# A change to a kernel

A Trainium2 kernel in Tile. Each change is traced through the code before it is run; then its result is given, and at the end why.

## The inputs

From the reference program:

~~~python
kernel_name = 'mk_prb_d2_jaxref_r8_9703f1'
~~~

The reference program's inputs, by name, type and shape:

~~~text
L0_attn_x: float32 [4, 256, 512]
L0_attn_Wq_d: float32 [512, 12]
L0_attn_bq_d: float32 [12]
L0_attn_W_qk: float32 [12, 128]
L0_attn_b_qk: float32 [128]
L0_attn_Wkv_d: float32 [512, 4]
L0_attn_bkv_d: float32 [4]
L0_attn_Wv_u: float32 [4, 512]
L0_attn_bv_u: float32 [512]
L0_attn_Wo: float32 [512, 512]
L0_attn_bo: float32 [512]
L0_ffn_W_gate: float16 [1792, 512]
L0_ffn_W_up: float16 [1792, 512]
L0_ffn_W_down: float16 [512, 1792]
L1_attn_in_proj_w: float32 [512, 2048]
L1_attn_conv_w: float32 [1024, 4]
L1_attn_conv_b: float32 [1024]
L1_attn_x_proj_w: float32 [64, 1024]
L1_attn_dt_proj_w: float32 [1024, 32]
L1_attn_dt_bias: float32 [1024]
L1_attn_A_log: float32 [1024, 16]
L1_attn_D_param: float32 [1024]
L1_attn_out_proj_w: float32 [512, 1024]
L1_attn_dt_ln_w: float32 [32]
L1_attn_B_ln_w: float32 [16]
L1_attn_C_ln_w: float32 [16]
L1_ffn_base_W: float32 [512, 512]
L1_ffn_router_W: float32 [8, 512]
L1_ffn_lora_A: float32 [8, 512, 16]
L1_ffn_lora_B: float32 [8, 16, 512]
~~~

## The kernel

This version passes the check below. Parts that the changes do not touch are left out, as marked.

~~~python
from contextlib import ExitStack
import concourse.bass as bass
import concourse.tile as tile
from concourse import mybir
from concourse._compat import with_exitstack
F16 = mybir.dt.float16
F32 = mybir.dt.float32
F32R = mybir.dt.float32r
AF = mybir.ActivationFunctionType
ALU = mybir.AluOpType
AX = mybir.AxisListType
PSUM = bass.MemoryType.PSUM
DRAM = bass.MemoryType.DRAM
P = 128
B, S, D = 4, 256, 512
T = B * S
NTB = T // P
HC = D // P
NH, KVL, QL = 32, 4, 12
M = 1792
MC = M // P
DIN, NST, KC, RK = 1024, 16, 4, 32
DC = DIN // P
NE, LR = 8, 16
NG = 4
NB = P // NG
LN_EPS = 1e-5
RMS_EPS = 1e-6
C_ID, C_REP, C_MK, C_MQ, C_REV, C_BLK, C_END = 0, 128, 256, 260, 264, 280, 344
V_CW, V_CB, V_DB, V_AL, V_D, V_END = 0, 4, 5, 6, 22, 23
# ... lines 31 to 55 left out
):
    nc = tc.nc
    mm = nc.tensor.matmul
    ctx.enter_context(tc.manual_schedule())
    keep = ctx.enter_context(tc.tile_pool(name="keep", bufs=1))
    x = keep.tile([P, NTB, D], F32, name="x")
    cst = keep.tile([P, C_END], F32, name="cst")
    def load_block(tb, eng):
        eng.dma_start(x[:, tb, :], x_d[tb * P : (tb + 1) * P, :])
    load_block(0, nc.scalar)
    nc.sync.dma_start(cst, cst_d)
    load_block(1, nc.scalar)
    load_block(2, nc.sync)
    load_block(3, nc.sync)
    ident = cst[:, C_ID : C_ID + P]
    rep = cst[:, C_REP : C_REP + P]
    eps = keep.tile([P, 3], F32, name="eps")
    nc.vector.memset(eps[:, 0:1], LN_EPS)
    nc.vector.memset(eps[:, 1:2], RMS_EPS)
    nc.vector.memset(eps[:, 2:3], -1.0)
    l0 = ctx.enter_context(ExitStack())
    psmm = ctx.enter_context(tc.tile_pool(name="psmm", bufs=3, space=PSUM))
    ps0 = ExitStack()
    pssc = ps0.enter_context(tc.tile_pool(name="pssc", bufs=2, space=PSUM))
    psav = ps0.enter_context(tc.tile_pool(name="psav", bufs=1, space=PSUM))
    att = ExitStack()
    ap1 = att.enter_context(tc.tile_pool(name="att", bufs=1, side="right"))
    wlat = ap1.tile([P, HC, 40], F32, name="wlat")
    nc.sync.dma_start(wlat[:, :, 0:32], wlat_d[:, :, 0:32])
    nc.sync.dma_start(wlat[:, :, 32:40], wlat_d[:, :, QL : QL + 8])
    wqk = ap1.tile([QL, 1 + 2 * P], F32, name="wqk")
    nc.sync.dma_start(wqk, wqk_d)
    blat = ap1.tile([P, 3], F32, name="blat")
    nc.sync.dma_start(blat, blat_d)
    mat = l0.enter_context(tc.tile_pool(name="mat", bufs=1))
    m_att = mat.tile([P, 2, D], F32, name="m_att")
    live = {}
    fold = ExitStack()
    make = fold.enter_context(tc.tile_pool(name="fold", bufs=1))
    bo = mat.tile([1, D + P], F32, name="bo")
    idh = ident.rearrange("p (g h r) -> p g h r", g=4, h=4)
    zq = make.tile([P, 4, 4 + P], F32, name="zq")
    nc.gpsimd.memset(zq, 0.0)
    zs = make.tile([40, 4, P], F32, name="zs")
    nc.gpsimd.memset(zs, 0.0)
    zz = make.tile([40, S], F32, name="zz")
    nc.gpsimd.memset(zz, 0.0)
    selq = ap1.tile([P, 4, 4 + P], F32R, name="selq")
    selk = ap1.tile([40, 4, P], F32R, name="selk")
    ks = ap1.tile([40, S], F32R, name="ks")
    mask = ap1.tile([P, 8], F32, name="mask")
    zk = ap1.tile([P, NTB, 56], F32, name="zk")
    nc.gpsimd.memset(zk, 0.0)
    mpl2 = []
    for i in range(2):
        t = ap1.tile([P, 2, 4, 32], F32, name=f"mpl{i}")
        nc.gpsimd.memset(t, 0.0)
        mpl2.append(t)
    def selections():
        zh = zq[:, :, 4:].rearrange("p g (h r) -> p g h r", h=4)
        for r in (0, 8):
            nc.gpsimd.tensor_copy(zh[:, :, :, r : r + 4], idh[:, :, :, 0:4])
        nc.gpsimd.tensor_copy(selq, zq)
        for h4 in range(4):
            for k in range(2):
                nc.gpsimd.tensor_copy(
                    zs[32 * k : 32 * k + 8, h4, 32 * h4 + 8 * k : 32 * h4 + 8 * k + 8].rearrange(
                        "p (a r) -> p a r", a=2
                    ),
                    ident[32 * k : 32 * k + 8, 32 * k : 32 * k + 4].unsqueeze(1)
                    .to_broadcast([8, 2, 4]),
                )
            nc.gpsimd.tensor_copy(
                zs[0:8, h4, 32 * h4 + 16 : 32 * h4 + 24], ident[0:8, 4:5].to_broadcast([8, 8])
            )
        nc.gpsimd.tensor_copy(selk, zs)
        nc.gpsimd.tensor_copy(ks, zz)
    def masks():
        nc.vector.tensor_reduce(
            mask, ident.rearrange("p (h r) -> p r h", h=4)[:, 16:24, :], AX.X, ALU.add
        )
        nc.vector.tensor_scalar_mul(mask, mask, -1.0)
    def fold_load():
        live["wvt"] = ffn.tile([P, 4, P], F32, tag="g", name="wvt", bufs=2)
        nc.sync.dma_start(live["wvt"], wvt_d)
        live["wo"] = ap1.tile([P, 4, D], F32, tag="pe", name="wo", bufs=2)
        nc.sync.dma_start(live["wo"], wo_d)
        nc.sync.dma_start(bo, bo_d)
    def fold_att(hf):
        wvt, wo = live["wvt"], live["wo"]
        pm = psmm.tile([P, D], F32, tag="mm", name="pm")
        for c in range(2):
            mm(pm, lhsT=wvt[:, 2 * hf + c, :], rhs=wo[:, 2 * hf + c, :],
               start=(c == 0), stop=(c == 1 and hf == 1))
        if hf == 0:
            mm(pm, lhsT=bo[:, D : D + P], rhs=bo[:, 0:D], start=False, stop=True)
        nc.scalar.copy(m_att[:, hf, :], pm)
    tok = {}
    def ln_begin(th):
        tok[th] = (
            ap1.tile([P, HC, 512], F32, tag="pe", name="xnT", bufs=2),
            tuple(ffn.tile([P, HC, 512], F32R, tag=f"x{n}", name=f"x{n}") for n in ("hi", "lo")),
            ap1.tile([P, 4, 2], F32, tag="ln_mv", name="mv"),
            ap1.tile([P, 4], F32, tag="ln_rs", name="rs"),
        )
    def ln_stats(th, i):
        mv = tok[th][2]
        st = ap1.tile([P, 6], F32, tag="ln_st", name="st", bufs=2)
        nc.vector.bn_stats(st, x[:, 4 * th + i, :])
        nc.vector.bn_aggr(mv[:, i, :], st)
    def ln_root(th, i, n):
        mv, rs = tok[th][2:]
        nc.scalar.activation(rs[:, i : i + n], mv[:, i : i + n, 1], AF.Sqrt, bias=eps[:, 0:1])
    def ln_scale(th, i, n):
        mv, rs = tok[th][2:]
        nc.vector.reciprocal(rs[:, i : i + n], rs[:, i : i + n])
        for k in range(i, i + n):
            xn = ap1.tile([P, D], F32, tag="ln_xn", name="xn", bufs=2)
            nc.vector.tensor_scalar(
                xn, x[:, 4 * th + k, :], mv[:, k, 0:1], rs[:, k : k + 1], ALU.subtract, ALU.mult
            )
            tok[th, k] = xn
    def ln_turn(th, i):
        xnT, (hi, lo) = tok[th][:2]
        pt = psmm.tile([P, HC, P], F32, tag="mm", name="pt")
        for hc in range(HC):
            nc.tensor.transpose(pt[:, hc, :], tok[th, i][:, hc * P : (hc + 1) * P], ident)
        w = slice(i * P, (i + 1) * P)
        nc.scalar.copy(hi[:, :, w], pt)
        nc.scalar.copy(xnT[:, :, w], pt)
        tok[th, i] = pt
    def ln_rest(th, i):
        hi, lo = tok[th][1]
        w = slice(i * P, (i + 1) * P)
        nc.vector.tensor_tensor(lo[:, :, w], tok[th, i], hi[:, :, w].bitcast(F32), ALU.subtract)
    qs, kms = {}, {}
    def latents(b):
        xnT = tok[b // 2][0][:, :, b % 2 * S : (b % 2 + 1) * S]
        pl = psmm.tile([P, 2, S], F32, tag="mm", name="pl")
        for hc in range(HC):
            mm(pl[:40, 0, :], lhsT=wlat[:, hc, :], rhs=xnT[:, hc, :],
               start=(hc == 0), stop=(hc == HC - 1))
        kT = ap1.tile([8, S], F32, tag="kT", name="kT")
        nc.scalar.activation(kT, pl[32:40, 0, :], AF.Identity, bias=blat[32:40, 2:3])
        nc.scalar.copy(ks[0:8, :], kT)
        nc.vector.tensor_tensor(ks[32:40, :], kT, ks[0:8, :].bitcast(F32), ALU.subtract)
        cq = ap1.tile([P, 512], F32, tag="rd", name="cq")[:QL, 0:S]
# ... lines 203 to 205 left out
        km = ap1.tile([P, 4, S], F32R, tag="km", name="km", bufs=2)
        for h in range(2):
            p = psmm.tile([P, 2, S], F32, tag="mm", name="pkm")
            for i in range(2):
                mm(p[:, i, :], lhsT=selk[:, 2 * h + i, :], rhs=ks, start=True, stop=True)
            (nc.scalar.copy if h else nc.vector.tensor_copy)(km[:, 2 * h : 2 * h + 2, :], p)
        kms[b] = km
        yield
        pq = psmm.tile([P, 2, S], F32, tag="mm", name="pq")
        q8 = ap1.tile([P, 2, S], F32, tag="q8", name="q8")
        for hf in range(2):
            mm(pq[:, hf, :], lhsT=wqk[:, 1 + hf * P : 1 + (hf + 1) * P], rhs=cq,
               start=True, stop=True)
        for hf in range(2):
            nc.vector.tensor_scalar(
                q8[:, hf, :], pq[:, hf, :], blat[:, hf : hf + 1], 1.0 / KVL**0.5,
                ALU.add, ALU.mult,
            )
        part = [ap1.tile([P, 2, S], F32R, tag=f"q{n}", name=f"q{n}") for n in ("hi", "lo")]
        nc.scalar.copy(part[0], q8)
        nc.vector.tensor_tensor(part[1], q8, part[0].bitcast(F32), ALU.subtract)
        yield
        pz = psmm.tile([P, 2, 8], F32, tag="mm", name="pz")
# ... lines 229 to 232 left out
        qg = ap1.tile([P, 4, 2, S], F32R, tag="qg", name="qg", bufs=2)
        qs[b] = qg
        for gq in range(4):
            p = psmm.tile([P, 2, S], F32, tag="mm", name="pqg")
            for hf in range(2):
                for k in range(2):
                    mm(p[:, hf, :], lhsT=selq[:, gq, 4 - 4 * k : 4 - 4 * k + P],
                       rhs=part[k][:, hf, :], start=(k == 0), stop=(k == 1))
            (nc.scalar.copy if gq % 2 else nc.vector.tensor_copy)(qg[:, gq], p)
            yield
    def scores_max(b, j):
        gq, hf, qb = j // 4, j // 2 % 2, j % 2
        sc = pssc.tile([P, 2, 512], F32, tag="sc", name="sc")
        for hp in range(2):
            mm(sc[:, hp, :], lhsT=qs[b][:, gq, hf, qb * P : (qb + 1) * P],
               rhs=kms[b][:, 2 * hp : 2 * hp + 2, :], start=True, stop=True)
        nc.vector.tensor_reduce(
            mpl2[b % 2][:, qb, :, 16 + 2 * gq + hf].rearrange("p (a i) -> p a i", a=2),
            sc.rearrange("p a (i k) -> p a i k", i=2), AX.X, ALU.max,
        )
    def put_max(b):
        pm = psmm.tile([P, S], F32, tag="mm", name="pmT")
# ... lines 255 to 267 left out
    def attend(b, k, t):
        c, h4 = k // 4, k % 4
        if t == 0:
            pes[b, k] = ap1.tile([P, 4, 512], F32, tag="pe", name="pe", bufs=2)
        sc = pssc.tile([P, 2, 512], F32, tag="sc", name="scT")
        for j in range(2):
            mm(sc[:, j, :], lhsT=kms[b][:, h4, c * P : (c + 1) * P], rhs=qs[b][:, 2 * t + j],
               start=True, stop=True)
        nc.scalar.activation(pes[b, k][:, 2 * t : 2 * t + 2, :], sc, AF.Exp)
    def weigh(b, k):
        c, h4 = k // 4, k % 4
        if k == 0:
            avs[b] = psav.tile([P, 2, S], F32, tag="av", name="av")
        for gq in range(4):
            mm(avs[b][32 * gq : 32 * gq + 32].rearrange("p a b -> p (a b)"),
               lhsT=zk[:, 2 * b + c, 24 - 8 * h4 : 56 - 8 * h4], rhs=pes[b, k][:, gq, :],
               start=(c == 0 and h4 == 0), stop=(c == 1 and h4 == 3))
    def normalize(b, ff):
        o8 = ap1.tile([P, 2, S], F32, tag="q8", name="o8")
        nc.scalar.copy(o8, avs[b])
        go(ff, 3)
        pd = psmm.tile([P, 2, S], F32, tag="mm", name="pden")
        mm(pd.rearrange("p a b -> p (a b)"), lhsT=rep, rhs=o8.rearrange("p a b -> p (a b)"),
           start=True, stop=True)
        rd = ap1.tile([P, 2, S], F32, tag="rd", name="rd")
# ... lines 293 to 302 left out
    NW = 2 * MC
    def load_w(i):
        if i < 2 * NW:
            t = ffn.tile([P, HC, P], F32R, tag="wgu", name="wgu", bufs=5)
            nc.gpsimd.dma_start(t, wgu_d[i % NW // 2, :, i % 2])
            wgus[i] = t
    def gate_up(th):
        hi, lo = hids[th]
        xs = tok[th][1]
        for m in range(MC):
            for k in range(2):
# ... lines 314 to 317 left out
                ps = psmm.tile([P, 512], F32, tag="mm", name="pg" if k == 0 else "pu")
# ... lines 319 to 324 left out
                if k == 0:
                    g = ffn.tile([P, 512], F32, tag="g", name="g", bufs=2)
# ... lines 327 to 333 left out
    def down(th, i):
        tb = 4 * th + i
        po = psmm.tile([P, D], F32, tag="mm", name="po")
# ... lines 337 to 340 left out
        for m in range(MC):
            for j in range(2):
                mm(po, lhsT=hids[th][j][:, m, i * P : (i + 1) * P], rhs=wd[:, m, :],
                   start=False, stop=(m == MC - 1 and j == 1))
            if m < MC - 1 or th:
                yield
        nc.vector.tensor_tensor(x[:, tb, :], x[:, tb, :], po, ALU.add)
        yield
    def go(gen, n=1000):
        for _ in range(n):
            if next(gen, 1) == 1:
                break
    def hidden(th):
        o8ns[th] = hid.tile([P, 2, 512], F32, tag="o8n", name="o8n")
        hids[th] = tuple(
            hid.tile([P, MC, 512], F32R, tag=f"h{n}", name=f"h{n}") for n in ("hi", "lo")
        )
    def attention(b, ff, after, first, step, side=()):
# ... lines 359 to 380 left out
    ffn = att.enter_context(tc.tile_pool(name="ffn", bufs=1, side="right"))
# ... lines 382 to 403 left out
    hid = l0.enter_context(tc.tile_pool(name="hid", bufs=1))
    wd = hid.tile([P, MC, D], F32R, name="wd")
# ... lines 406 to 412 left out
    for j in range(16):
        scores_max(0, j)
        if j in (4, 8):
            fold_att(j // 8)
            go(ff, 1)
        else:
            go(ff, 2 if j % 3 else 1)
        if j % 2 == 1:
            go(second, 1)
    go(second)
    attention(0, ff, True, 8, 4)
    attention(1, ff, False, 8, 2, [(ln_begin, 1)] + [(ln_stats, 1, i) for i in range(4)]
              + [(ln_root, 1, 0, 4), (ln_scale, 1, 0, 2)])
# ... lines 426 to 447 left out
    ff = gate_up(1)
    attention(2, ff, True, 10, 4)
    attention(3, ff, False, 10, 4)
    go(ff)
    att.close()
    ps0.close()
    w1 = ctx.enter_context(tc.tile_pool(name="w1", bufs=1, side="right"))
    psx = ctx.enter_context(tc.tile_pool(name="psx", bufs=1, space=PSUM))
    psy = ctx.enter_context(tc.tile_pool(name="psy", bufs=1, space=PSUM))
    psb = ctx.enter_context(tc.tile_pool(name="psb", bufs=1, space=PSUM))
    scr = ctx.enter_context(tc.tile_pool(name="scr", bufs=4, space=DRAM))
    HALF = DC // 2
    NP = DC // 2
    NU = NST // NG
    PER = DC * NU
    xns, xcs, nrms, dts, szs, crows = {}, {}, {}, {}, {}, {}
    def weights(d, c0):
        t = w1.tile([P, 2, HC, P], F32, tag="w_in", name="w_in", bufs=3)
        nc.sync.dma_start(t, d[:, c0 : c0 + 2])
        return t
    w_of = {}
    w_of["x", 0, 0] = weights(inx_d, 0)
    vec = w1.tile([P, DC, V_END], F32, name="vec")
    nc.sync.dma_start(vec, vec_d)
    w_of["x", 0, 1] = weights(inx_d, 2)
    xpw = w1.tile([P, DC, 64], F32, name="xpw")
    nc.sync.dma_start(xpw, xp_d)
    lnw = w1.tile([64, 1], F32, name="lnw")
    nc.sync.dma_start(lnw, lnw_d)
    dtw = w1.tile([RK, DIN], F32, name="dtw")
    nc.sync.dma_start(dtw, dtw_d)
    w_of["x", 0, 2] = weights(inx_d, 4)
    al = w1.tile([P, DC, NG, NST], F32, tag="u", name="al")
    for n in range(NG):
        for k in range(NG):
            nc.sync.dma_start(
                al[n * NB : (n + 1) * NB, :, k, :],
                vec_d[k * NB : (k + 1) * NB, :, V_AL : V_AL + NST],
            )
    aneg = w1.tile([P, DC, NG, NU], F32, name="aneg")
    stack = w1.tile([P, NB], F32, name="stack")
    bcsel = w1.tile([64, 2, NU, P], F32, name="bcsel")
    nc.vector.tensor_copy(
        bcsel.rearrange("p k g (n j) -> p (k g n) j", n=NG),
        ident[0:64, RK : RK + 2 * NST].unsqueeze(2).to_broadcast([64, 2 * NST, NB]),
    )
    nc.vector.tensor_reduce(stack, ident.rearrange("p (n j) -> p j n", n=NG), AX.X, ALU.add)
    dgs = w1.tile([P, DC, P], F32, name="dgs")
    pads = []
    for i in range(2):
        t = w1.tile([P, 2, KC - 1 + S], F32, name=f"pad{i}")
        nc.gpsimd.memset(t[:, :, 0 : KC - 1], 0.0)
        pads.append(t)
    decay = []
    def decay_tile(pool):
        t = pool.tile([P, NG, S], F32, name=f"decay{len(decay)}")
        nc.gpsimd.memset(t[:, :, 0:1], 0.0)
        decay.append(t)
    decay_tile(w1)
    ysum = psy.tile([P, S], F32, name="ysum")
    brow = [psb.tile([P, 2, S], F32, name=f"brow{i}") for i in range(2)]
    def odd(b):
        return act if b % 2 else w1
    def exp_set():
        nc.scalar.preload_act_table_set("natural_log_exp_and_others")
    def inv_root(out, v, e):
        nc.scalar.activation(out, v, AF.Ln, bias=e)
        nc.scalar.activation(out, out, AF.Exp, scale=-0.5)
    def norm_stats(b):
        mv = w1.tile([P, 2, 2], F32, tag="mv1", name="mv1", bufs=2)
        for i in range(2):
            st = w1.tile([P, 6], F32, tag="st1", name="st1", bufs=2)
            nc.vector.bn_stats(st, x[:, 2 * b + i, :])
            nc.vector.bn_aggr(mv[:, i, :], st)
        rs = w1.tile([P, 2], F32, tag="rsn", name="rsn", bufs=2)
        inv_root(rs, mv[:, :, 1], eps[:, 0:1])
        live["ln", b] = mv, rs
    def norm_scale(b):
        mv, rs = live["ln", b]
        sh = w1.tile([P, 2], F32, tag="sh1", name="sh1", bufs=2)
        nc.vector.scalar_tensor_tensor(sh, mv[:, :, 0], -1.0, rs, ALU.mult, ALU.mult)
        out = []
        for i in range(2):
            t = w1.tile([P, D], F32, tag="xnt", name="xnt", bufs=2)
            nc.scalar.activation(t, x[:, 2 * b + i, :], AF.Identity, bias=sh[:, i : i + 1],
                                 scale=rs[:, i : i + 1])
            out.append(t)
        live["xnt", b] = out
    def norm_turn(b, i):
        pt = psmm.tile([P, HC, P], F32, tag="mm", name="pt")
        for hc in range(HC):
            nc.tensor.transpose(pt[:, hc, :], live["xnt", b][i][:, hc * P : (hc + 1) * P], ident)
        live["pt", b, i] = pt
    def norm_copy(b, i):
        if i == 0:
            xns[b] = odd(b).tile([P, HC, S], F32, tag="xn1T", name="xn1T")
        nc.scalar.copy(xns[b][:, :, i * P : (i + 1) * P], live["pt", b, i])
    def px_mm(b, p, i):
        if i == 0:
            live["px", b, p] = psmm.tile([P, 2, S], F32, tag="mm", name="px")
        w, px = w_of["x", b, p], live["px", b, p]
        for hc in range(HC):
            mm(px[:, i, :], lhsT=w[:, i, hc, :], rhs=xns[b][:, hc, :],
               start=(hc == 0), stop=(hc == HC - 1))
    def conv_in(b, p):
        px = live["px", b, p]
        if p == 0:
            xcs[b] = (act if b % 3 else w1).tile([P, DC, S], F32, tag=f"xc{b % 3}", name="xc")
        nc.scalar.copy(pads[p % 2][:, :, KC - 1 :], px)
        for i in range(2):
            v = vec[:, 2 * p + i, :]
            nc.scalar.activation(xcs[b][:, 2 * p + 1, :] if i else px[:, 0, :], px[:, i, :],
                                 AF.Identity, bias=v[:, V_CB : V_CB + 1],
                                 scale=v[:, V_CW + KC - 1 : V_CW + KC])
        tp = w1.tile([P, KC - 1, S], F32, tag="tap", name="tap")
        for k in range(KC - 1):
            nc.scalar.activation(tp[:, k, :], pads[p % 2][:, 1, k : k + S], AF.Identity,
                                 scale=vec[:, 2 * p + 1, V_CW + k : V_CW + k + 1])
        live["tap"] = tp
    def conv_taps(b, p):
        px, c = live["px", b, p], 2 * p
        for k in range(KC - 1):
            nc.vector.scalar_tensor_tensor(
                px[:, 0, :] if k < KC - 2 else xcs[b][:, c, :], pads[p % 2][:, 0, k : k + S],
                vec[:, c, V_CW + k : V_CW + k + 1], px[:, 0, :], ALU.mult, ALU.add,
            )
        xc = xcs[b][:, c + 1, :]
        for k in range(KC - 1):
            nc.gpsimd.tensor_tensor(xc, xc, live["tap"][:, k, :], ALU.add)
    def conv_silu(b, z=None):
        nc.scalar.activation(xcs[b], xcs[b], AF.Silu)
        if z is not None:
            gate_silu(*z)
        else:
            exp_set()
    def pp_mm(b, h):
        if h == 0:
            live["pp"] = psmm.tile([P, 2, S], F32, tag="mm", name="pp")
        for c in range(h * HALF, (h + 1) * HALF):
            mm(live["pp"][:64, 0, :], lhsT=xpw[:, c, :], rhs=xcs[b][:, c, :],
               start=(c == 0), stop=(c == DC - 1))
    def pp_square(b):
        pp = live["pp"]
        sq = w1.tile([64, S], F32, tag="sq", name="sq")
        nc.scalar.activation(sq, pp[:64, 0, :], AF.Square)
        mm(pp[:64, 1, :], lhsT=cst[:64, C_BLK : C_BLK + 64], rhs=sq, start=True, stop=True)
        live["rs"] = w1.tile([64, S], F32, tag="sq", name="rs1")
        inv_root(live["rs"], pp[:64, 1, :], eps[:64, 1:2])
    def pp_norm(b):
        rs = live["rs"]
        nrms[b] = w1.tile([64, S], F32, tag="nrm", name="nrm")
        nc.vector.scalar_tensor_tensor(
            nrms[b], live["pp"][:64, 0, :], lnw[:, 0:1], rs, ALU.mult, ALU.mult
        )
    def b_rows(b, i):
        for g in (2 * i, 2 * i + 1):
            mm(brow[i][:, g % 2, :], lhsT=bcsel[:, 0, g, :], rhs=nrms[b], start=True, stop=True)
    def c_rows(b, i):
        pc = psmm.tile([P, 2, S], F32, tag="mm", name="pcr")
        for j in range(2):
            mm(pc[:, j, :], lhsT=bcsel[:, 1, 2 * i + j, :], rhs=nrms[b], start=True, stop=True)
        if i == 0:
            crows[b] = odd(b).tile([P, NU, S], F32, tag="cr", name="cr")
        nc.scalar.copy(crows[b][:, 2 * i : 2 * i + 2, :], pc)
    def step_in(b, h, q):
        if q == 0:
            dts[b, h] = odd(h).tile([P, HALF, S], F32, tag="dt", name="dt")
            live["u"] = w1.tile([P, HALF, S], F32, tag="u", name="u")
        pd = psmm.tile([P, 2, S], F32, tag="mm", name="pdt")
        for i in range(2):
            c = h * HALF + 2 * q + i
            mm(pd[:, i, :], lhsT=dtw[:, c * P : (c + 1) * P], rhs=nrms[b][0:RK, :],
               start=True, stop=True)
        for i in range(2):
            j = 2 * q + i
            db = vec[:, h * HALF + j, V_DB : V_DB + 1]
            nc.scalar.activation(live["u"][:, j, :], pd[:, i, :], AF.Abs, bias=db)
            nc.scalar.activation(dts[b, h][:, j, :], pd[:, i, :], AF.Relu, bias=db)
    def step_exp(b, h, q=slice(0, 4)):
        if q.start == 0:
            live["lw"] = w1.tile([P, HALF, S], F32, tag="lw", name="lw")
            live["e"] = w1.tile([P, HALF, S], F32, tag="e", name="e")
        u, w, e = (live[n][:, q, :] for n in ("u", "lw", "e"))
        nc.scalar.activation(u, u, AF.Exp, scale=-1.0)
        nc.scalar.activation(w, u, AF.Identity, bias=1.0)
        nc.scalar.activation(e, w, AF.Identity, bias=eps[:, 2:3])
        nc.scalar.activation(w, w, AF.Ln)
    def step_out(b, h, q, k):
        s = slice(2 * q, 2 * q + 2)
        e, dt = live["e"][:, s, :], dts[b, h][:, s, :]
        if k == 0:
            nc.gpsimd.tensor_tensor(e, live["u"][:, s, :], e, ALU.subtract)
        elif k == 1:
            nc.gpsimd.tensor_tensor(e, e, live["lw"][:, s, :], ALU.add)
        else:
            nc.gpsimd.tensor_tensor(dt, dt, e, ALU.add)
            send("dt", b, 2 * h + q, dt)
    def step_x(b, p):
        du = w1.tile([P, 2, S], F32, tag="xnt", name="du", bufs=2)
        q = 2 * (p % (NP // 2))
        nc.gpsimd.tensor_tensor(
            du, dts[b, p // (NP // 2)][:, q : q + 2, :], xcs[b][:, 2 * p : 2 * p + 2, :], ALU.mult
        )
        send("du", b, p, du)
    def send(n, b, p, t):
        live[n, b, p] = scr.tile([2, P, S], F32, tag=n, name=f"{n}d")
        nc.sync.dma_start(live[n, b, p].rearrange("c p t -> p c t"), t)
    def spread(n, b, c):
        t = w1.tile([P, NG, S], F32, tag=f"{n}s", name=f"{n}s", bufs=2)
        src = live[n, b, c // 2][c % 2].rearrange("(k j) t -> j k t", k=NG)
        for i in range(NG):
            nc.sync.dma_start(t[i * NB : (i + 1) * NB], src)
        live[n + "s", b, c] = t
    def pz_mm(b, p, i):
        if i == 0:
            live["pz", b, p] = psmm.tile([P, 2, S], F32, tag="mm", name="pz1")
        w, pz = w_of["z", b, p], live["pz", b, p]
        for hc in range(HC):
            mm(pz[:, i, :], lhsT=w[:, i, hc, :], rhs=xns[b][:, hc, :],
               start=(hc == 0), stop=(hc == HC - 1))
    def gate_silu(b, *ps):
        for p in ps:
            szs[b, p] = act.tile([P, 2, S], F32, tag="sz", name="sz", bufs=4)
            nc.scalar.activation(szs[b, p], live["pz", b, p], AF.Silu)
        exp_set()
    def decays(u):
        b, c, g = u // PER, u % PER // NU, u % NU
        da = decay[u % len(decay)]
        for k in range(NG):
            nc.scalar.activation(da[:, k, 1:], live["dts", b, c][:, k, 1:], AF.Exp,
                                 scale=aneg[:, c, k, g : g + 1])
    def scan_in(u):
        b, c, g = u // PER, u % PER // NU, u % NU
        bx = psx.tile([P, NG, S], F32, tag="bx", name="bx")
        nc.vector.tensor_tensor(
            bx, brow[g // 2][:, g % 2, :].unsqueeze(1).to_broadcast([P, NG, S]), live["dus", b, c], ALU.mult
        )
        live["bx"] = bx
    def scan(u, parts=1):
        b, c, g = u // PER, u % PER // NU, u % NU
        da, bx = decay[u % len(decay)], live["bx"]
        h = act.tile([P, NG, S], F32, tag="h", name="h", bufs=2)
        hc = act.tile([P, NG, S], F32, tag="hc", name="hc", bufs=3)
        for k in range(parts):
            n = slice(k * NG // parts, (k + 1) * NG // parts)
            nc.vector.tensor_tensor_scan(
                h[:, n].rearrange("p n t -> p (n t)"), da[:, n].rearrange("p n t -> p (n t)"),
                bx[:, n].rearrange("p n t -> p (n t)"), 0.0, ALU.mult, ALU.add,
            )
            nc.gpsimd.tensor_tensor(
                hc[:, n], h[:, n],
                crows[b][:, g, :].unsqueeze(1).to_broadcast([P, NG // parts, S]), ALU.mult,
            )
        live["hc", u] = hc
    def states_sum(u):
        b, c, g = u // PER, u % PER // NU, u % NU
        hc = live.pop(("hc", u))
        if g == 0:
            mm(ysum, lhsT=dgs[:, c, :], rhs=xcs[b][:, c, :], start=True, stop=False)
        for k in range(NG):
            mm(ysum[k * NB : (k + 1) * NB, :], lhsT=stack, rhs=hc[:, k, :],
               start=False, stop=(g == NU - 1))
    def close_chunk(b, c):
        nc.vector.tensor_tensor(
            xcs[b][:, c, :], ysum, szs[b, c // 2][:, c % 2, :], ALU.mult
        )
    def router(b, i):
        if i == 0:
            live["ml"] = act.tile([P, 2, NE + P], F32, tag="ml", name="ml")
        pr = psmm.tile([P, NE + P], F32, tag="mm", name="pr")
        for hc in range(HC):
            mm(pr, lhsT=xns[b][:, hc, i * P : (i + 1) * P], rhs=rl[:, hc, :],
               start=(hc == 0), stop=(hc == HC - 1))
        nc.scalar.copy(live["ml"][:, i, :], pr)
    m1 = w1.tile([P, 2], F32, name="m1")
    b2 = w1.tile([P, 2], F32, name="b2")
    ex = w1.tile([P, 2, NE], F32, name="ex")
    sel2 = w1.tile([P, 2, NE], F32, name="sel2")
    rev = cst[:, C_REV : C_REV + 2 * NE].rearrange("p (i e) -> p i e", e=NE)
    def over(v):
        return v.unsqueeze(2).to_broadcast([P, 2, NE])
    def first_of(out, tmp, val, top):
        nc.vector.tensor_reduce(top, val, AX.X, ALU.max)
        nc.vector.tensor_tensor(tmp, val, over(top), ALU.is_equal)
        nc.vector.tensor_tensor(tmp, tmp, rev, ALU.mult)
        nc.vector.tensor_reduce(m1, tmp, AX.X, ALU.max)
        nc.vector.tensor_tensor(out, tmp, over(m1), ALU.is_equal)
    def route_exp(b):
        lg = live["ml"][:, :, 0:NE]
        nc.vector.tensor_reduce(m1, lg, AX.X, ALU.max)
        nc.vector.tensor_tensor(ex, lg, over(m1), ALU.subtract)
        nc.scalar.activation(ex, ex, AF.Exp)
    def route(b):
        w = psx.tile([P, NG, S], F32, tag="bx", name="w")
        m2 = w[:, 0, 0:2]
        sel, best, tmp = (
            w[:, k, 0 : 2 * NE].rearrange("p (i e) -> p i e", e=NE) for k in (1, 2, 3)
        )
        first_of(sel, sel, ex, m2)
        nc.vector.scalar_tensor_tensor(best, sel, -4.0, ex, ALU.mult, ALU.add)
        first_of(sel2, tmp, best, b2)
        nc.vector.tensor_tensor(sel, sel, sel2, ALU.add)
        nc.vector.tensor_tensor(sel, sel, ex, ALU.mult)
        nc.vector.tensor_tensor(m2, m2, b2, ALU.add)
        nc.vector.reciprocal(b2, m2)
        nc.vector.scalar_tensor_tensor(sel, sel, 2.0, over(b2), ALU.mult, ALU.mult)
        mid = act.tile([P, 2, NE, LR], F32, tag="mid", name="mid")
        for i in range(2):
            nc.vector.tensor_tensor(
                mid[:, i], live["ml"][:, i, NE:].rearrange("p (e r) -> p e r", r=LR),
                sel[:, i, :].unsqueeze(2).to_broadcast([P, NE, LR]), ALU.mult,
            )
        live["mid"] = mid
    def expert_turn(b):
        pt = psmm.tile([P, S], F32, tag="mm", name="pt1")
        for i in range(2):
            nc.tensor.transpose(
                pt[:, i * P : (i + 1) * P], live["mid"][:, i].rearrange("p e r -> p (e r)"), ident
            )
        live["mt"] = act.tile([P, S], F32, tag="mt", name="mt")
        nc.scalar.copy(live["mt"], pt)
    def dense(b, i, k):
        if k == 0:
            live["po", b, i] = psmm.tile([P, D], F32, tag="mm", name="po1")
        for hc in (2 * k, 2 * k + 1):
            mm(live["po", b, i], lhsT=xns[b][:, hc, i * P : (i + 1) * P], rhs=bw[:, hc, :],
               start=(hc == 0), stop=False)
    def expert_out(b, i):
        mm(live["po", b, i], lhsT=live["mt"][:, i * P : (i + 1) * P], rhs=lb,
           start=False, stop=False)
    def out_mm(b, i, c):
        mm(live["po", b, i], lhsT=xcs[b][:, c, i * P : (i + 1) * P], rhs=ow[:, c, :],
           start=False, stop=(c == DC - 1))
    def out_x(b, i):
        tb = 2 * b + i
        nc.vector.tensor_tensor(x[:, tb, :], x[:, tb, :], live.pop(("po", b, i)), ALU.add)
        nc.sync.dma_start(out_d[tb * P : (tb + 1) * P, :], x[:, tb, :])
    def load_x(b, p):
        w_of["x", b, p] = weights(inx_d, 2 * p)
    def load_z(b, p):
        w_of["z", b, p] = weights(inz_d, 2 * p)
# ... lines 789 to 797 left out
    for p in range(NP):
# ... lines 799 to 802 left out
        if p == 0:
            load_x(0, 3)
            for c in range(DC):
                nc.gpsimd.tensor_scalar(
                    dgs[:, c, :], ident, vec[:, c, V_D : V_D + 1], 1.0, ALU.mult, ALU.mult
                )
        elif p < 3:
# ... lines 810 to 812 left out
    go(ff, 14)
    for n in range(NG):
        w = slice(n * NB, (n + 1) * NB)
        nc.scalar.activation(
            aneg[w], al[w].rearrange("p c k (g n) -> p c k g n", n=NG)[:, :, :, :, n], AF.Exp
        )
    nc.gpsimd.tensor_scalar(aneg, aneg, -1.0, 1.0, ALU.mult, ALU.mult)
    pp_mm(0, 0)
    pp_mm(0, 1)
# ... lines 822 to 824 left out
    for q in range(2):
        step_in(0, 0, q)
        step_exp(0, 0, slice(2 * q, 2 * q + 2))
        for k in range(3):
            step_out(0, 0, q, k)
        step_x(0, q)
        spread("dt", 0, q)
        spread("du", 0, q)
    b_rows(0, 0)
    c_rows(0, 0)
    go(ff, 4 * (MC + 2) - 35)
    scan_in(0)
    l0.close()
    act = ctx.enter_context(tc.tile_pool(name="act", bufs=1))
    decay_tile(act)
    decay_tile(act)
    bw = act.tile([P, HC, D], F32, name="bw")
    rl = act.tile([P, HC, NE + P], F32, name="rl")
    lb = act.tile([P, D], F32, name="lb")
    ow = act.tile([P, DC, D], F32, name="ow")
# ... lines 845 to 848 left out
    at, late_at = {}, {}
    def put(b, s, f, *a):
        at.setdefault(b * PER + s, []).append((f, a))
    def put_late(b, s, f, *a):
        late_at.setdefault(b * PER + s, []).append((f, a))
    for b in range(B):
        nxt = b + 1
        if b:
            put(b, 0, b_rows, b, 1)
            put(b, 0, spread, "du", b, 1)
            for c in range(DC):
                put(b, c // 2, out_mm, b - 1, 1, c)
            put(b, 5, out_x, b - 1, 1)
            put(b, 4, dense, b - 1, 0, 0)
            put(b, 5, dense, b - 1, 0, 1)
# ... lines 864 to 866 left out
            put(b, 15, out_x, b - 1, 0)
        else:
            for p in range(2):
                for i in range(2):
                    put(b, 2 * p + i, pz_mm, b, p, i)
        put(b, 0 if b else 4, gate_silu, b, 0, 1)
        put(b, 1, step_in, b, 1, 0)
        put(b, 2, step_in, b, 1, 1)
        put(b, 3, step_exp, b, 1)
        for q in range(2):
            for k in range(3):
                put(b, 5 + 3 * q + k, step_out, b, 1, q, k)
        for p in (2, 3):
# ... lines 880 to 890 left out
        if nxt < B:
# ... lines 892 to 907 left out
            put_late(b, 20, pp_norm, nxt)
            put(b, 21, step_in, nxt, 0, 0)
            put(b, 22, step_in, nxt, 0, 1)
            put(b, 22, c_rows, nxt, 0)
            put(b, 23, step_exp, nxt, 0)
            put(b, 23, c_rows, nxt, 1)
            for q in range(2):
                for k in range(3):
                    put(b, 24 + 3 * q + k, step_out, nxt, 0, q, k)
            put(b, 27, step_x, nxt, 0)
            put(b, 27, spread, "dt", nxt, 0)
            put(b, 29, spread, "du", nxt, 0)
            put(b, 30, step_x, nxt, 1)
            put(b, 30, b_rows, nxt, 0)
            put(b, 31, spread, "dt", nxt, 1)
            put(b, 23, load_z, nxt, 0)
            put(b, 25, load_z, nxt, 1)
            for k, u in enumerate((27, 28, 29, 31)):
                put(b, u, pz_mm, nxt, k // 2, k % 2)
            put(b, 16, router, b, 0)
            put(b, 20, router, b, 1)
            put(b, 22, route_exp, b)
            put(b, 23, route, b)
            put(b, 24, expert_turn, b)
            put(b, 25, dense, b, 1, 0)
            put(b, 26, dense, b, 1, 1)
            put(b, 27, expert_out, b, 1)
        else:
            put(b, 6, router, b, 0)
            put(b, 7, router, b, 1)
            put(b, 9, route_exp, b)
            put(b, 10, route, b)
            put(b, 12, expert_turn, b)
            put(b, 17, dense, b, 0, 0)
            put(b, 18, dense, b, 0, 1)
            put(b, 18, expert_out, b, 0)
            put(b, 20, dense, b, 1, 0)
            put(b, 21, dense, b, 1, 1)
            put(b, 21, expert_out, b, 1)
    total = B * PER
    late = []
    decays(0)
    decays(1)
    b_rows(0, 1)
    c_rows(0, 1)
    for u in range(total + 2):
        if u + 2 < total:
            decays(u + 2)
        for f, a in at.get(u, ()):
            f(*a)
        if u < total:
            if u:
                scan_in(u)
        last = u - 2
        if last >= 0 and last % NU == NU - 1:
            c = last % PER // NU
            close_chunk(last // PER, c)
            if last // PER == B - 1:
                late.append(c)
        if u < total:
            scan(u, 1 if u < total - 1 else 4)
            if u == 0:
                go(ff)
        for f, a in late_at.get(u, ()):
            f(*a)
        if late and u >= total - PER + 22:
            c = late.pop(0)
            for i in range(2):
                out_mm(B - 1, i, c)
        if 1 <= u <= total:
            states_sum(u - 1)
    for i in range(2):
        for c in late:
            out_mm(B - 1, i, c)
        out_x(B - 1, i)
def _layout(i):
    import numpy as np
    def f32(shape):
        return np.zeros(shape, np.float32)
    def chunked(w, n=P):
        return w.reshape(-1, n, w.shape[1]).transpose(1, 0, 2)
    row = np.arange(P)
    hh, r, h4 = row // 8, row % 8, (row // 8) % 4
# ... lines 991 to 996 left out
    cst[:, C_REV : C_REV + 2 * NE] = np.tile(np.arange(NE, 0, -1), 2)[None, :]
# ... lines 998 to 1027 left out
    )
    lora_a = i["L1_ffn_lora_A"].transpose(1, 0, 2).reshape(D, NE * LR)
    return {
        "x": i["L0_attn_x"].reshape(T, D),
        "cst": cst,
# ... lines 1033 to 1050 left out
        "rl": chunked(np.concatenate([i["L1_ffn_router_W"].T, lora_a], axis=1)),
        "lb": i["L1_ffn_lora_B"].reshape(NE * LR, D),
    }
def kernel(**inputs):
# ... lines 1055 to 1060 left out
    for name, a in laid.items():
        a = np.ascontiguousarray(a)
        arrays[f"in_{name}"] = a
        args.append(
            nc.dram_tensor(f"in_{name}", a.shape, mybir.dt.from_np(a.dtype), kind="ExternalInput").ap()
        )
    args.append(nc.dram_tensor("out_0", (T, D), F32, kind="ExternalOutput").ap())
    with tile.TileContext(nc) as tc:
        block_kernel(tc, *args)
    r = run_bass_kernel_spmd(nc, [arrays], core_ids=[0])
    return r.results[0]["out_0"].reshape(B, S, D)
~~~

## The check

Each version is built for the chip and then run in the instruction-level simulator with its race detector on. The run must end, and the outputs must be finite and agree with the reference within bounds. A version can fail by a data race, a semaphore race, a deadlock, NaN or inf, wrong values, a read of memory that it has not written, or a refusal by the build. The simulator fills memory that was never written with NaN and refuses most reads of bytes that still belong to an earlier tile. Tile gives a tile its slot at its first write; tiles of one tag take their slots in the order in which the code first writes them, while other ready work may be reordered; a deadlock over slots is found when the kernel is built. The race detector takes semaphore waits and drains, with what follows from them, as order. Queue order serves between TensorE's matmuls and transposes, except in the row-tile case below; on another engine it does not order a compute instruction's write after an earlier compute instruction's read, whatever the distance. It also counts as data races, when nothing orders them, two engines on one PSUM bank and 32-partition quadrant, reads included; two matmuls from different row tiles of one tiling mode into one bank and quadrant; and two Pool instructions in which different Q7 cores both read or both write the same 16 partitions, the cores being counted from each operand's start partition. A wait on an engine's compute instruction covers its earlier compute instructions. Most reads of SBUF or PSUM bytes last written under another tensor's name are refused, padding included.

## Change 1, to the kernel above

~~~diff
--- before.py
+++ after.py
@@ -69,10 +69,12 @@
     load_block(3, nc.sync)
     ident = cst[:, C_ID : C_ID + P]
     rep = cst[:, C_REP : C_REP + P]
-    eps = keep.tile([P, 3], F32, name="eps")
+    eps = keep.tile([P, 4], F32, name="eps")
     nc.vector.memset(eps[:, 0:1], LN_EPS)
     nc.vector.memset(eps[:, 1:2], RMS_EPS)
     nc.vector.memset(eps[:, 2:3], -1.0)
+    nc.vector.memset(eps[:, 3:4], 0.0)
+    zero = eps[:, 3:4]
     l0 = ctx.enter_context(ExitStack())
     psmm = ctx.enter_context(tc.tile_pool(name="psmm", bufs=3, space=PSUM))
     ps0 = ExitStack()
@@ -504,8 +506,10 @@
         nc.gpsimd.memset(t[:, :, 0:1], 0.0)
         decay.append(t)
     decay_tile(w1)
-    ysum = psy.tile([P, S], F32, name="ysum")
     brow = [psb.tile([P, 2, S], F32, name=f"brow{i}") for i in range(2)]
+    ysum = brow[1][:, 1, :]
+    dhalf = psy.tile([P, 2, S], F32, name="dhalf")
+    nc.vector.memset(dhalf[:, :, 0:1], 0.0)
     def odd(b):
         return act if b % 2 else w1
     def exp_set():
@@ -600,15 +604,21 @@
             nrms[b], live["pp"][:64, 0, :], lnw[:, 0:1], rs, ALU.mult, ALU.mult
         )
     def b_rows(b, i):
-        for g in (2 * i, 2 * i + 1):
+        for g in ((0, 1), (2,))[i]:
             mm(brow[i][:, g % 2, :], lhsT=bcsel[:, 0, g, :], rhs=nrms[b], start=True, stop=True)
     def c_rows(b, i):
         pc = psmm.tile([P, 2, S], F32, tag="mm", name="pcr")
-        for j in range(2):
-            mm(pc[:, j, :], lhsT=bcsel[:, 1, 2 * i + j, :], rhs=nrms[b], start=True, stop=True)
+        n = 1 if i == 2 else 2
+        for j in range(n):
+            mm(pc[:, j, :], lhsT=bcsel[:, 0, NU - 1, :] if i == 2 else bcsel[:, 1, 2 * i + j, :],
+               rhs=nrms[b], start=True, stop=True)
         if i == 0:
             crows[b] = odd(b).tile([P, NU, S], F32, tag="cr", name="cr")
-        nc.scalar.copy(crows[b][:, 2 * i : 2 * i + 2, :], pc)
+        if i == 2:
+            live["b3"] = w1.tile([P, S], F32, tag="b3", name="b3")
+            nc.scalar.copy(live["b3"], pc[:, 0, :])
+        else:
+            nc.scalar.copy(crows[b][:, 2 * i : 2 * i + 2, :], pc)
     def step_in(b, h, q):
         if q == 0:
             dts[b, h] = odd(h).tile([P, HALF, S], F32, tag="dt", name="dt")
@@ -667,38 +677,66 @@
                start=(hc == 0), stop=(hc == HC - 1))
     def gate_silu(b, *ps):
         for p in ps:
-            szs[b, p] = act.tile([P, 2, S], F32, tag="sz", name="sz", bufs=4)
+            szs[b, p] = act.tile([P, 2, S], F32, tag="sz", name="sz", bufs=3)
             nc.scalar.activation(szs[b, p], live["pz", b, p], AF.Silu)
         exp_set()
-    def decays(u):
-        b, c, g = u // PER, u % PER // NU, u % NU
-        da = decay[u % len(decay)]
-        for k in range(NG):
-            nc.scalar.activation(da[:, k, 1:], live["dts", b, c][:, k, 1:], AF.Exp,
-                                 scale=aneg[:, c, k, g : g + 1])
+    def place(u):
+        return u // PER, u % PER // NU, u % NU
+    def apart(u):
+        return u % NU == NU - 1
+    def decays(u, half=0):
+        b, c, g = place(u)
+        da = decay[g] if g < NU - 1 else dhalf
+        if half:
+            da = live["bx"] = psx.tile([P, NG, S], F32, tag="bx", name="dlast")[:, 0:2]
+            nc.scalar.copy(da[:, 1, 0:1], zero)
+        for k in range(NG) if g < NU - 1 else range(2):
+            nc.scalar.activation(da[:, k, 1:], live["dts", b, c][:, k + 2 * half, 1:], AF.Exp,
+                                 scale=aneg[:, c, k + 2 * half, g : g + 1])
     def scan_in(u):
-        b, c, g = u // PER, u % PER // NU, u % NU
+        b, c, g = place(u)
+        if apart(u):
+            bx = live["bx", u] = act.tile([P, NG, S], F32, tag="bxs", name="bxs")
+            nc.gpsimd.tensor_tensor(
+                bx, live["b3"].unsqueeze(1).to_broadcast([P, NG, S]), live["dus", b, c],
+                ALU.mult,
+            )
+            return
         bx = psx.tile([P, NG, S], F32, tag="bx", name="bx")
         nc.vector.tensor_tensor(
             bx, brow[g // 2][:, g % 2, :].unsqueeze(1).to_broadcast([P, NG, S]), live["dus", b, c], ALU.mult
         )
         live["bx"] = bx
-    def scan(u, parts=1):
-        b, c, g = u // PER, u % PER // NU, u % NU
-        da, bx = decay[u % len(decay)], live["bx"]
-        h = act.tile([P, NG, S], F32, tag="h", name="h", bufs=2)
-        hc = act.tile([P, NG, S], F32, tag="hc", name="hc", bufs=3)
+    def recur(h, da, bx):
+        nc.vector.tensor_tensor_scan(
+            h.rearrange("p n t -> p (n t)"), da.rearrange("p n t -> p (n t)"),
+            bx.rearrange("p n t -> p (n t)"), 0.0, ALU.mult, ALU.add,
+        )
+    def outputs(u, n):
+        b, c, g = place(u)
+        hc, h = live["hc", u], live["h"]
+        nc.gpsimd.tensor_tensor(
+            hc[:, n], h[:, n],
+            crows[b][:, g, :].unsqueeze(1).to_broadcast([P, n.stop - n.start, S]), ALU.mult,
+        )
+    def scan(u, half=0, parts=1):
+        if not half:
+            live["h"] = act.tile([P, NG, S], F32, tag="h", name="h", bufs=2)
+            live["hc", u] = act.tile([P, NG, S], F32, tag="hc", name="hc", bufs=3)
+        h = live["h"]
+        if not apart(u):
+            recur(h, decay[u % NU], live["bx"])
+            outputs(u, slice(0, NG))
+            return
+        da, bx = live["bx"] if half else dhalf, live["bx", u]
         for k in range(parts):
-            n = slice(k * NG // parts, (k + 1) * NG // parts)
-            nc.vector.tensor_tensor_scan(
-                h[:, n].rearrange("p n t -> p (n t)"), da[:, n].rearrange("p n t -> p (n t)"),
-                bx[:, n].rearrange("p n t -> p (n t)"), 0.0, ALU.mult, ALU.add,
-            )
-            nc.gpsimd.tensor_tensor(
-                hc[:, n], h[:, n],
-                crows[b][:, g, :].unsqueeze(1).to_broadcast([P, NG // parts, S]), ALU.mult,
-            )
-        live["hc", u] = hc
+            n = slice(k * 2 // parts, (k + 1) * 2 // parts)
+            m = slice(n.start + 2 * half, n.stop + 2 * half)
+            recur(h[:, m], da[:, n], bx[:, m])
+            if parts > 1:
+                outputs(u, m)
+        if half and parts == 1:
+            outputs(u, slice(0, NG))
     def states_sum(u):
         b, c, g = u // PER, u % PER // NU, u % NU
         hc = live.pop(("hc", u))
@@ -751,7 +789,7 @@
         nc.vector.tensor_tensor(m2, m2, b2, ALU.add)
         nc.vector.reciprocal(b2, m2)
         nc.vector.scalar_tensor_tensor(sel, sel, 2.0, over(b2), ALU.mult, ALU.mult)
-        mid = act.tile([P, 2, NE, LR], F32, tag="mid", name="mid")
+        mid = act.tile([P, 2, NE, LR], F32, tag="mt", name="mid")
         for i in range(2):
             nc.vector.tensor_tensor(
                 mid[:, i], live["ml"][:, i, NE:].rearrange("p (e r) -> p e r", r=LR),
@@ -854,7 +892,7 @@
     for b in range(B):
         nxt = b + 1
         if b:
-            put(b, 0, b_rows, b, 1)
+            put(b, 1, b_rows, b, 1)
             put(b, 0, spread, "du", b, 1)
             for c in range(DC):
                 put(b, c // 2, out_mm, b - 1, 1, c)
@@ -911,6 +949,7 @@
             put(b, 22, c_rows, nxt, 0)
             put(b, 23, step_exp, nxt, 0)
             put(b, 23, c_rows, nxt, 1)
+            put(b, 31, c_rows, nxt, 2)
             for q in range(2):
                 for k in range(3):
                     put(b, 24 + 3 * q + k, step_out, nxt, 0, q, k)
@@ -945,19 +984,28 @@
             put(b, 21, dense, b, 1, 1)
             put(b, 21, expert_out, b, 1)
     total = B * PER
-    late = []
+    late, held = [], []
     decays(0)
     decays(1)
     b_rows(0, 1)
     c_rows(0, 1)
+    c_rows(0, 2)
     for u in range(total + 2):
+        parts = 1 if u < total - 1 else 2
+        if u < total and apart(u):
+            decays(u, 1)
+            scan(u, 0, parts)
         if u + 2 < total:
             decays(u + 2)
         for f, a in at.get(u, ()):
             f(*a)
-        if u < total:
-            if u:
-                scan_in(u)
+        if u and u < total and not apart(u):
+            scan_in(u)
+        if u + 2 < total and apart(u + 2):
+            scan_in(u + 2)
+        for v in held:
+            states_sum(v)
+        held = []
         last = u - 2
         if last >= 0 and last % NU == NU - 1:
             c = last % PER // NU
@@ -965,7 +1013,7 @@
             if last // PER == B - 1:
                 late.append(c)
         if u < total:
-            scan(u, 1 if u < total - 1 else 4)
+            scan(u, apart(u), parts)
             if u == 0:
                 go(ff)
         for f, a in late_at.get(u, ()):
@@ -975,7 +1023,10 @@
             for i in range(2):
                 out_mm(B - 1, i, c)
         if 1 <= u <= total:
-            states_sum(u - 1)
+            if (u + 1) % NU == 2 and u < total:
+                held.append(u - 1)
+            else:
+                states_sum(u - 1)
     for i in range(2):
         for c in late:
             out_mm(B - 1, i, c)
~~~

### Trace

1. Hunks in order.
- `eps` grows to 4 columns; `zero = eps[:, 3:4]`.
- `ysum` becomes `brow[1][:, 1, :]`. The `psy` bank now holds `dhalf` [P,2,S], and its column 0 is memset.
- `b_rows(b,1)` makes only g=2. `c_rows(b,2)` makes the g=3 row through a `psmm` tile of tag "mm" (bufs=3) into `live["b3"]` (w1).
- "sz" goes from 4 to 3 buffers. `decays(u, half)` uses `decay[g]`, `dhalf`, or a `psx` tile of tag "bx" (bufs=1) named "dlast".
- `scan_in` for g=3 builds "bxs" (act) on Pool. `recur`, `outputs` and `scan(u, half, parts)` are new.
- `mid` moves to tag "mt".
- `b_rows(b,1)` moves to step 1; `c_rows(nxt,2)` is put at step 31.
- The main loop gains the early half scan, `scan_in(u + 2)` and `held`.

2. PSUM space: `psmm` 3 banks, `psx` 4 KiB = 2, `psy` 2 KiB = 1, `psb` 2. The sum is 8 of 8, as before.

3. Can `start=True` in `b_rows(b,1)` break an open `ysum` group in the same bank? The Trainium skill's PSUM page says such a matmul clears the written bits, but not the data, of the whole bank in the written quadrants. The group of the last chunk of batch 0 ends with `states_sum(31)` at the end of u=32. `b_rows(1,1)` runs at u=33, `close_chunk` reads `ysum` at u=33, and the next opening matmul (g=0) is held until u=34. No group is open at u=33. The B row loses only bits when `ysum` starts, and nothing accumulates on it. This closes.

4. Does g=2 still find its B row? `scan_in(34)` reads `brow[1][:, 0, :]` after `b_rows(1,1)` at u=33. Within u=34 the held `states_sum(32)` comes after that read in code, and both belong to one tensor in one bank, so Tile orders the two engines. This closes.

5. Operands of `recur`. For g<3, `decay[g]` is SBUF and `live["bx"]` PSUM. For g=3 first half, `dhalf` is PSUM and `bxs` SBUF; second half, `dlast` is PSUM and `bxs` SBUF. Each scan has one PSUM input, which is legal. The Pool multiply in `scan_in` reads `b3` and `dus` in SBUF only, so it touches no PSUM.

6. Decay buffers. `decay` has three tiles and g is 0..2. `decays(6)` at u=4 goes to `decay[2]`, last read by `scan(2)`. `decays(7)` at u=5 goes to `dhalf`, last read at u=3. The second half reads `dts` of chunk c at u=4c+3 instead of 4c+1. The visible `spread("dt", nxt, 0)` at 27 and `(nxt, 1)` at 31 come after `decays(u, 1)` at the loop top, so the two "dts" slots hold. The spreads for chunks 2 to 7 sit in left-out lines.

7. First trips of the new loop. At u=1, `scan_in(3)` writes `bxs` from `b3`, which was made by `c_rows(0, 2)`. At u=2, `scan_in(2)` and `scan(2)` use the "bx" slot. At u=3, `decays(3,1)` takes that slot as "dlast"; `scan(3,0)` uses `dhalf`, and `scan(3,1)` uses "dlast". The names resolve.

8. Are all bytes of "dlast" that `scan(3,1)` reads written? The writes are `nc.scalar.copy(da[:, 1, 0:1], zero)` and `da[:, k, 1:]` for k=0,1. Nothing writes `da[:, 0, 0:1]`. `recur(h[:, m], da[:, n], bx[:, m])` has n=slice(0,2), so it reads `da[:, 0, 0]`. That word was last written as part of tile "bx" of u=2. The scan's start value 0.0 would cancel a finite number, but the check refuses the read itself. This is a certain stale read (G), met at u=3 when the program is run.

9. Is the single "bx" slot also used by others? `route` does `w = psx.tile([P, NG, S], F32, tag="bx", name="w")` and is put at step 23 for b<3. 23 % 4 = 3, so u=23 is an apart step. Code order at u=23: `decays(23, 1)` takes the slot; `scan(23, 0)`; `at.get(23)` runs `route`, whose first Vector write into `w` needs the slot; then `scan(23, 1)` on Vector is the last reader of "dlast". So `w` waits for a release that depends on a Vector instruction written after it. Before the change, `scan(22)` had ended the use of "bx" before `route`, and `scan_in(23)` came after it. In written order on Vector this is a cycle.

10. "mm" slots around step 31. `dense(b,1,0)` opens `po` at 25, held until `out_x` at the next batch's step 5. `pz_mm` opens pz 0 at 27 and pz 1 at 29, both held until `gate_silu` at step 0 of the next batch. That is 3 of 3. `c_rows(nxt, 2)` at 31 asks for a fourth. Its `nc.scalar.copy(live["b3"], ...)` stands on ScalarE before the `gate_silu` that would free pz 0, and its matmul stands on TensorE before `pz_mm(nxt,1,1)`. In written order this is a second cycle.

11. Can reordering dissolve steps 9 and 10? `scan(23, 1)` needs nothing from `route`, and the Silu of pz 0 needs nothing from `c_rows`. A scheduler free to take other ready work could therefore pass both places. The kernel, however, enters `tc.manual_schedule()`, and its placement (`at`, `late_at`, no "mm" tile opened between 29 and the Silu in the visible puts) fits an engine order taken as written. The printed lines do not define that call, so this part is likely, not certain.

12. Remaining places. "hc": at u=4c+2 the held sum runs before `scan`, and at most 3 tiles live. "mt": `mid` is read by the transposes before the `mt` copy takes the slot; the next `route` is far later. "sz" with 3: at the next batch's step 0, tile 3 of the old batch plus two new ones make 3; the call for pairs 2 and 3 is in left-out lines. `b3`: the last read is `scan_in(31)` at 29, the rewrite at 31. SBUF net growth is about 2 KiB in act and 1 KiB in w1; the total cannot be formed.

13. Weighing: the version does not pass. The unwritten `da[:, 0, 0]` is certain on every schedule but is met only in the run. The slot cycles at `route` (u=23) and `c_rows(nxt, 2)` (u=31) are met earlier, in the build, if the manual schedule keeps the written order. The forecast is a deadlock over slots at build, with the stale read as the close second.

Verdict before the run: it deadlocks (chance of passing: 4 in 100).

### Result

The version deadlocked.

~~~text
DeadlockException: Deadlock detected!
Tile w_3357 (needed by I-3358, InstTensorReduce from kernel.py::768) is waiting for a slot of tag 'bx' of pool 'psx' (bufs=1); all of that tag's slots are held by dlast_3331.
If the tiles on a line above must be live at the same time, raise bufs= for their tag or give some of them another tag.
  line 1119, in kernel: with tile.TileContext(nc) as tc:
~~~

## Trying a fix

Step 9 names the cycle: `w_3357`, the first write of `route` at u=23, waits for tag 'bx' (bufs=1) of `psx`, held by `dlast_3331` until `scan(23, 1)`. Steps 8 and 10 name two further slips, mended too: the unwritten `da[:, 0, 0:1]`, and the fourth "mm" tile at step 31.

~~~diff
--- before.py
+++ after.py
@@ -690,5 +690,6 @@
         if half:
             da = live["bx"] = psx.tile([P, NG, S], F32, tag="bx", name="dlast")[:, 0:2]
-            nc.scalar.copy(da[:, 1, 0:1], zero)
+            for k in range(2):
+                nc.scalar.copy(da[:, k, 0:1], zero)
         for k in range(NG) if g < NU - 1 else range(2):
             nc.scalar.activation(da[:, k, 1:], live["dts", b, c][:, k + 2 * half, 1:], AF.Exp,
@@ -894,4 +895,5 @@
         if b:
             put(b, 1, b_rows, b, 1)
+            put(b, 1, c_rows, b, 2)
             put(b, 0, spread, "du", b, 1)
             for c in range(DC):
@@ -950,5 +952,4 @@
             put(b, 23, step_exp, nxt, 0)
             put(b, 23, c_rows, nxt, 1)
-            put(b, 31, c_rows, nxt, 2)
             for q in range(2):
                 for k in range(3):
@@ -967,5 +968,5 @@
             put(b, 20, router, b, 1)
             put(b, 22, route_exp, b)
-            put(b, 23, route, b)
+            put(b, 24, route, b)
             put(b, 24, expert_turn, b)
             put(b, 25, dense, b, 1, 0)
~~~

At step 24 `route` follows the last read of "dlast" and precedes `scan_in(24)` and `expert_turn`. At step 1 `c_rows` follows the Silu that frees two "mm" slots; `b3` was last read at step 29 and is needed next by `scan_in` at step 1. Both first columns are now written. The risk lies in left-out puts: the "dts" spreads, and `gate_silu` of pairs 2 and 3 with three "sz" slots. Chance of passing: 77 in 100.

The patched version passed the check.

The run confirms that the patched version builds and passes the check; it was not run on a chip. The patch cures the cycle. Neither the column write nor the moved `c_rows` was tested alone. `route` and `expert_turn` now share step 24, which gives up the step between them, and the B row is made two steps later. The "dts" and "sz" doubts in the forecast were guesses at left-out lines; no fault showed there.

## Why change 1 failed

The rule comes from the stated check: a tile takes its slot at its first write, so where an engine keeps its written order, that write must not stand before that engine's last read of the tile that holds the only slot.

In the first kernel `scan(22)` had finished with "bx" before `route`, and `scan_in(23)` came after it. At step 24 this order holds again: `scan(23, 1)` is past and `scan_in(24)` is still to come.

On a chip. The build stops while the instructions are being ordered, so no program exists and nothing reaches a chip.

The trace in hindsight. The forecast before the first run was right, and step 9 decided it. Step 12 is false in "about 2 KiB in act": `bxs` adds 4 KiB, "sz" drops 2 KiB and `mid` sharing "mt" drops 1 KiB, so act grows by 1 KiB. Step 11's doubt is settled for `route`: reordering did not dissolve the cycle. Step 6 and the "sz" check in step 12 left part to unprinted lines. The unwritten `da[:, 0, 0:1]` of step 8 and the "mm" shortage of step 10 lay behind the build stop, so no run showed either; the patched version has neither.

To carry over. When a change makes a tile of a bufs=1 tag live across a scheduled list of calls, take each call that first writes another tile of that tag, take its step number modulo the period at which the long-lived tile returns, and, where each engine keeps its written order, check that it does not land between that tile's first write and a last read that is on the same engine as the new write or depends on it.
